# A change to a kernel

A Trainium2 kernel in raw Bass. Each change is traced through the code before it is run; then its result is given, and at the end why.

## The inputs

From the reference program:

~~~python
kernel_name = 'mk_xattn_seq_d2_seqx_r8_a01c1d'
~~~

The reference program's inputs, by name, type and shape:

~~~text
x: float32 [2, 512, 128]
ctx_768: float32 [2, 154, 96]
L0_xattn_Wq: float32 [128, 128]
L0_xattn_bq: float32 [128]
L0_xattn_Wk: float32 [96, 128]
L0_xattn_bk: float32 [128]
L0_xattn_Wv: float32 [96, 128]
L0_xattn_bv: float32 [128]
L0_xattn_Wo: float32 [128, 128]
L0_xattn_bo: float32 [128]
L0_xattn_ln_g: float32 [128]
L0_xattn_ln_b: float32 [128]
L0_xattn_W1: float32 [128, 512]
L0_xattn_b1: float32 [512]
L0_xattn_W2: float32 [512, 128]
L0_xattn_b2: float32 [128]
L1_xattn_Wq1: float32 [128, 1024]
L1_xattn_Wk1: float32 [128, 1024]
L1_xattn_Wv1: float32 [128, 1024]
L1_xattn_Wo1: float32 [1024, 128]
L1_xattn_bo1: float32 [128]
L1_xattn_Wq2: float32 [128, 1024]
L1_xattn_Wk2: float32 [96, 1024]
L1_xattn_Wv2: float32 [96, 1024]
L1_xattn_Wo2: float32 [1024, 128]
L1_xattn_bo2: float32 [128]
L1_xattn_Wp: float32 [128, 1024]
L1_xattn_bp: float32 [1024]
L1_xattn_Wf: float32 [512, 128]
L1_xattn_bf: float32 [128]
L1_xattn_g1: float32 [128]
L1_xattn_b1: float32 [128]
L1_xattn_g2: float32 [128]
L1_xattn_b2: float32 [128]
L1_xattn_g3: float32 [128]
L1_xattn_b3: float32 [128]
~~~

## The kernel

This version passes the check below. Parts that the changes do not touch are left out, as marked.

~~~python
import itertools
from contextlib import ExitStack
import concourse.bass as bass
from concourse import mybir
P = 128
D = 128
B = 2
N = 512
NT = B * N // P
TB = N // P
C = 96
S = 154
# ... lines 13 to 15 left out
H = 16
HD0 = D // H
HD = 64
INNER = H * HD
FF = 4 * D
EPS = 1e-5
NPAIR = B * H // 2
PAIRS = H // 2
NG = 2 * NPAIR
HN = N // 2
# ... lines 26 to 32 left out
COL = dict(bq0=0, bk0=4, nq0=8, nk0=9, ln_g=10, ln_b=11, b1=12, g1=16, c1=17, g2=18, c2=19, g3=20, c3=21, bp=22, low=30, bv0=31, tile=32, ones=36)
NCOL = 37
ROW = dict(bo0=0, b20=1, bo1=2, bo2=3, bf=4)
def build(nc, a, out):
    ctx = ExitStack()
    with ctx:
        def sb(name, shape, dt=F32):
            return ctx.enter_context(nc.sbuf_tensor(name, shape, dt))
        def sem(name):
            return ctx.enter_context(nc.semaphore(name))
        cols = sb("cols", [P, NCOL])
# ... lines 44 to 46 left out
        ctxT = sb("ctxT", [C, B * S + 8])
        X = sb("X", [P, NT, D])
        xnT = sb("xnT", [P, B * N])
        xh = sb("xh", [P, B * N], F32R)
        xl = sb("xl", [P, B * N], F32R)
        Wq = sb("Wq", [D, 2, INNER], F32R)
        Wk = sb("Wk", [D, 2, INNER], F32R)
        Wv = sb("Wv", [D, 2, INNER], F32R)
# ... lines 55 to 59 left out
        AT = sb("AT", [P, 8, B * N])
# ... lines 61 to 67 left out
        st6 = sb("st6", [P, TB, 6])
# ... lines 69 to 80 left out
        wo0 = work[:, 1, N // 2:N // 2 + D]
        O = psums[:, 2, :, :].rearrange("p h (t d) -> p (h t) d", d=D)
        XC = xnT[:, :].rearrange("p (t d) -> p t d", d=D)
        w1 = w12[:, 0:FF]
        w2 = w12[:, FF:2 * FF].rearrange("p (m d) -> p m d", m=4)
        Wv2 = w12[0:C, :]
        Wk2 = w12[0:C, :]
        wp = V[:, TB, :]
        wf = V[:, TB + 1, 0:FF].rearrange("p (m d) -> p m d", m=4)
        whole1 = PT[:, 0, 5:7, :], PT[:, 1, 5:7, :], PT[:, :, 7, :]
        Vflat = V[:, :, :].rearrange("p t n -> p (t n)")
        V0all = Vflat[:, 0:1280]
        V0last = O.rearrange("p t d -> p (t d)")
        V0cells = V0all.rearrange("p (k u w) -> p k u w", u=4, w=16)
        wq0 = Vflat[:, 1600:2112].rearrange("p (t n) -> p t n", t=4)
        wk0 = Vflat[0:C, 2112:2624].rearrange("p (t n) -> p t n", t=4)
        wv0 = Vflat[0:C, 2624:2752]
        maxw0 = maxw[:, :, :, :].rearrange("p b t (a g f) -> p b t a g f", a=2, g=2)
        PT1 = PT[:, :, :, :].rearrange("p a (c h) n -> p a c h n", h=2)
        def whole0(n, half):
            k = n % 3
            at = 2752 + 2664 * half + 2 * N * k
            return Vflat[:, at:at + (2 * N if k < 2 else 4 * S)]
        ST = [ctx.enter_context(nc.psum_tensor(f"ST{i}", [P, 2, N], F32)) for i in range(2)]
        PV = ctx.enter_context(nc.psum_tensor("PV", [P, N], F32))
        DEN = ctx.enter_context(nc.psum_tensor("DEN", [P, N], F32))
        M = [ctx.enter_context(nc.psum_tensor(f"M{i}", [P, N], F32)) for i in range(2)]
        ld = {k: sem(f"ld_{k}") for k in ("xT0", "xT1", "wq0", "wk0", "ctxT", "wv0", "cols", "rows", "x", "ident", "wo0", "sel",
                                          "w1", "w2", "wq1", "wk1", "wv1", "wo1", "wq2", "wk2", "wv2", "wo2", "wp", "wf")}
# ... lines 110 to 135 left out
        cp0_done = sem("cp0_done")
# ... lines 137 to 159 left out
        def pair(g):
            ph = self_att if g < NPAIR else cross_att
            return ph, g - ph.first
# ... lines 163 to 172 left out
        o_done = [sem(f"o_done{i}") for i in range(3)]
        xc_done = [sem(f"xc_done{i}") for i in range(4)]
        t_done = [sem(f"t_done{i}") for i in range(4)]
        xn_done = [sem(f"xn_done{i}") for i in range(4)]
        o_read = [sem(f"o_read{i}") for i in range(3)]
        w1_done = sem("w1_done")
        gelu_done = sem("gelu_done")
        w2_done = sem("w2_done")
        w2_read = sem("w2_read")
        resid_done = sem("resid_done")
# ... lines 183 to 193 left out
        full_done1 = [sem(f"xfull{i}_done") for i in range(3)]
        xl_done = [sem(f"xl{i}_done") for i in range(3)]
        rs_done = [sem(f"rs_done{i}") for i in range(4)]
        bias_done = [sem(f"bias_done{i}") for i in range(4)]
        act_step = sem("act_step")
        dve_step = sem("dve_step")
        pool_step = sem("pool_step")
# ... lines 201 to 207 stand in the diff
        def split_parts(n):
            b, k = n // 3, n % 3
            if k < 2:
                return Q0[:, 2 * k:2 * k + 2, b * N:(b + 1) * N], 2 * N, COL["nq0"]
            return K0[:, :, b, 0:S], 4 * S, COL["nk0"]
# ... lines 213 to 226 left out
        def second_bank(b):
            return DEN[:, :] if b == 0 else half_bank(("w2", b))
# ... lines 229 to 234 left out
        def rows_of(b, half=None):
# ... lines 236 to 240 left out
        def _(pe):
# ... lines 242 to 250 left out
            def claim_m(freed=None, count=0):
# ... lines 252 to 254 left out
                if freed is None:
                    m_count[0] += 1
                    freed, count = m_free, m_count[0]
                    max_bank.append(k % 2)
# ... lines 259 to 264 stand in the diff
                return claim_m(freed, count)[:, :]
            def loaded(*keys):
                for key in keys:
                    if key not in seen:
                        seen.add(key)
                        pe.wait_ge(ld[key], 16)
            def hold(count, dst):
                for _ in range(count):
                    pe.matmul(dst[:, 0:N // 2], zeros, work[:, 1, 0:N // 2], start=True, stop=True)
# ... lines 274 to 294 left out
            def values0():
# ... lines 296 to 298 left out
                for b in range(B):
                    k = b * S
                    pe.matmul(u[:, b * D:(b + 1) * D], ctxT[:, k:k + S1], wv0, start=True, stop=True)
                    for g in range(4):
                        at, w = slice(2 * D + 32 * b, 2 * D + 32 * b + 32), slice(32 * g, 32 * g + 32)
# ... lines 304 to 310 left out
            def maxima0(n, *units):
                pe.wait_ge(split_done[n // TB], 3)
                if wide0(n):
                    for k in units:
                        u = claim(("m0", n, k), m0_free, TB * n + k + 1)
                        for v in range(2):
                            for a in range(2):
                                ins = scores_max0(u[:, a], n, 2 * (k // 2) + v, 2 * (k % 2) + a)
                        ins.then_inc(m0_full, 1)
                else:
                    for k in units[::2]:
                        m = claim_m(), claim_m()
                        for v in range(2):
                            for a in range(2):
                                ins = scores_max0(m[a], n, 2 * (k // 4) + v, k % 4 + a)
                                if v == 1:
                                    ins.then_inc(m_full, 1)
            def turn0(n):
                if wide0(n):
                    loaded("ident")
                    pe.wait_ge(m0_free, TB * (n + 1))
                    m = claim(("turn0", n), less0, n + 1)[:, 0, :]
                else:
                    pe.wait_ge(m_free, m_count[0])
                    turn0_bank[n] = len(m_uses) % 2
                    m = claim_m(less0, n + 1)
                for qt in range(TB):
                    ins = pe.transpose(m[:, qt * P:(qt + 1) * P], maxw[:, n % 2, qt, :], ident[:, :])
                ins.then_inc(t0_full, 1)
            def scores0(n, *units):
                b, t = n // TB, n % TB
                q = slice(b * N, (b + 1) * N)
                for u in units:
# ... lines 344 to 351 left out
                    elif b == 0:
# ... lines 353 to 356 left out
                        else:
                            pe.wait_ge(cp0_done, 1)
# ... lines 359 to 370 left out
            def weigh0(n, c):
# ... lines 372 to 375 left out
                    pe.wait_ge(full_done, 6)
                if n == 2 and c == 0:
                    pe.wait_ge(exp0_done, scores0_count(2, 4))
# ... lines 379 to 385 stand in the diff
                        pe.matmul(half0_bank[t // 2][32 * g:32 * g + 32, :], V0all[:, at:at + 32], PT0[:, n % 2, g, :],
                                  start=(t % 2 == 0), stop=False)
                else:
                    if n == 0:
                        pe.wait_ge(v0_last, 5)
                    at = (b * TB + t) * P
                    pe.matmul(half0_bank[t // 2][:, :], V0last[:, at:at + P], PT0[:, n % 2, 4, :],
                              start=False, stop=(t % 2 == 1)).then_inc(pv0_done, 1)
            def to_queries0(b, s):
                pe.wait_ge(cp0_done, 2 * b + s + 1)
                u = claim(("n0", b, s), mul0_done, 2 * b + s + 1)
                for qt in range(TB):
                    at = b * N + qt * P
                    ins = pe.transpose(u[:, 0, qt * P:(qt + 1) * P], AT[:, 5 + s, at:at + P], ident[:, :])
                ins.then_inc(tn0_full, 1)
            def back0(b):
                pe.wait_ge(mul0_done, 2 * b + 2)
                u = claim_half(("b0", b), norm0_done, b + 1, b == 1)
                for qt in range(TB):
                    at = b * N + qt * P
                    ins = pe.transpose(u[:, qt * P:(qt + 1) * P], AT[:, 7, at:at + P], ident[:, :])
                ins.then_inc(back0_full, 1)
# ... lines 408 to 421 stand in the diff
            def hidden(b):
                loaded("w1")
                pe.wait_ge(xn_done[0], b + 1)
                for n in (2 * b, 2 * b + 1):
# ... lines 426 to 457 stand in the diff
            queries0(0)
            queries0(1)
            loaded("ctxT", "wk0")
# ... lines 461 to 473 left out
            for n in range(TB):
# ... lines 475 to 483 left out
                else:
                    pe.wait_ge(full_done, 6)
                    hold(HOLD0, PV)
                scores0(n, 2)
                maxima0(n + 1, 3)
                scores0(n, 3)
# ... lines 490 to 531 stand in the diff
                return ins
            def values(n, t):
                r = P if n == 0 else SC
                if n == 0:
                    pe.wait_ge(split_w["v1"], 1)
                    pe.wait_ge(xl_done[0], t // TB + 1)
                u = claim(("v", n, t), va_done[n], t + 1)
                k = slice(t * r, (t + 1) * r)
                for v in range(2):
                    c = slice(v * N, (v + 1) * N)
                    if n == 0:
                        ins = three(u[:, v, :], (xh[:, k], xl[:, k]), (Wv[:, 0, c], Wv[:, 1, c]))
# ... lines 544 to 550 stand in the diff
                    if ph is self_att:
                        pe.wait_ge(split_w["q1"], 1)
                        pe.wait_ge(split_w["k1"], 1)
                    else:
# ... lines 555 to 571 stand in the diff
                    pe.wait_ge(ph.hi, i + 1)
                r = R[:, g % 3, 0]
                m = claim_m()
                for qt, at in ((c, 0),) if ph is self_att else ((2 * c, 0), (2 * c + 1, S)):
                    ins = pe.matmul(m[:, at:at + ph.NK], r[head(h), 0, qt * P:(qt + 1) * P], r[head(h), 1, 0:ph.NK],
                                    start=True, stop=True)
                ins.then_inc(m_full, 1)
            def scores_max(g, c):
                for h in range(2):
                    head_max(g, c, h)
# ... lines 582 to 585 left out
            def scores(g, c, unit=None, at=(4, 4)):
# ... lines 587 to 595 left out
                for n in range(5 if unit is not None else 4):
                    for h in range(2):
# ... lines 598 to 600 left out
                        part = n - (unit is not None and n > at[h])
# ... lines 602 to 688 left out
            def out_last(half):
                pe.wait_ge(norm_done, 12 + 2 * (half + 1))
                pe.wait_ge(glu_done, 3)
                for t in range(TB // 2):
                    at = N + HN * half + t * P
# ... lines 694 to 696 left out
                ins.then_inc(o_done[2], 1)
            def turn_last(half):
                pe.wait_ge(xc_done[3], half + 2)
                first, count = rows_of(1, half)
# ... lines 701 to 703 left out
            def gated_last(half, k):
                pe.wait_ge(xn_done[3], half + 2)
                pe.wait_ge(xl_done[2], half + 2)
                u = claim(("wpl", half, k), glu_done, TB + 4 * half + 2 * (k + 1))
                for v in range(2):
                    for w in range(2):
                        at = (FF if v == 0 else 0) + (2 * k + w) * P
# ... lines 711 to 713 left out
            def last_product(dst, first, count):
                for t in range(count):
                    at = (first + t) * P
                    for m in range(4):
# ... lines 718 to 731 stand in the diff
                ph, i = pair(g)
                if g + 1 == NG:
                    beside = {}
                elif ph is cross_att:
# ... lines 736 to 815 left out
        def _(sp):
            def load(key, dst, src):
                sp.dma_start(dst, src).then_inc(ld[key], 16)
# ... lines 819 to 827 left out
            sp.wait_ge(warm_set, 1)
            load("wo0", wo0, a["wo0"].rearrange("p o d -> p (o d)"))
            load("sel", selflat, a["sel"])
            load("x", X[:, :, :], a["x"].rearrange("b (t p) d -> p (b t) d", p=P))
            load("w1", w1, a["w1"])
            load("w2", w2, a["w2"].rearrange("(m p) d -> p m d", p=P))
# ... lines 834 to 840 stand in the diff
            sp.wait_ge(split_w["q2"], 1)
            load("wk2", Wk2, a["wk2"])
            sp.wait_ge(self_att.pv, NPAIR)
            load("wp", wp, a["wp"])
            load("wf", wf, a["wf"].rearrange("(m p) d -> p m d", p=P))
            sp.wait_ge(o_done[1], B)
# ... lines 847 to 849 left out
            for k, (first, count) in enumerate(stores):
                sp.wait_ge(y_done, k + 1)
                b, t = first // TB, first % TB
                sp.dma_start(y[:, b, t:t + count], X[:, first:first + count, :]).then_inc(stored, 16)
            sp.wait_ge(stored, 16 * len(stores))
        @block.gpsimd
        def _(pool):
# ... lines 857 to 861 left out
            pool.memset(ctxT[:, B * S:B * S + 8], 0.0).then_inc(pad_zero, 1)
# ... lines 863 to 886 left out
            def diagonal_values0():
# ... lines 888 to 891 left out
                for g in range(4):
                    r = slice(32 * g, 32 * g + S2)
                    pool.tensor_copy(cells[r, :, 32 * g:32 * g + 32],
                                     V0all[r, 1024:1280].rearrange("p (n w) -> p n w", w=32)).then_inc(v0_last, 1)
                pool.wait_ge(v0_last, 5)
            pool.wait_ge(k0d_zero, B)
            diagonal0(0)
            for n in range(3, 6):
# ... lines 900 to 904 left out
                pool.tensor_tensor(dst, whole0(n, 1).rearrange("p (t k) -> p t k", k=w),
                                   whole0(n, 0).rearrange("p (t k) -> p t k", k=w), ALU.add).then_inc(split_done[1], 1)
# ... lines 907 to 912 left out
            def split_weights(key, w, whole):
                pool.wait_ge(ld["w" + key], 16)
                lead, trail = (w[:, k, :].rearrange("p (a n) -> p a n", a=2) for k in range(2))
                link(pool.tensor_copy(lead, whole))
                pool.tensor_tensor(trail, whole, lead.bitcast(F32), ALU.subtract).then_inc(split_w[key], 1)
            for k, key in enumerate(("q1", "k1", "v1")):
# ... lines 919 to 925 stand in the diff
            def add_bias(n, name, b, half=None):
                if n == 1:
                    pool.wait_ge(xc_done[1], b + 1)
                first, count = rows_of(b, half)
                for t in range(first, first + count):
# ... lines 931 to 983 left out
        def _(act):
# ... lines 985 to 1015 left out
            def exponentials0(n, *units):
                for u in units:
                    act.wait_ge(st0_done, scores0_count(n, u))
                    if n >= 2 and u == 0:
                        act.wait_ge(pv0_done, n - 1)
                    if n < TB:
                        src = M[scores0_bank[n, u]] if u < 4 else last0_bank(n)
                        ins = act.activation(PT0[:, n % 2, u, :], src[:, :], ACT.Exp, scale=HD0 ** -0.5)
                    elif u < 2:
                        ins = act.activation(PT0[:, n % 2, 2 * u:2 * u + 2, :], bank(("s0", n, u))[:, :, :], ACT.Exp,
                                             scale=HD0 ** -0.5)
                    else:
                        ins = act.activation(PT0[:, n % 2, 4, :], bank(("s0", n, u))[:, 0, :], ACT.Exp, scale=HD0 ** -0.5)
                    ins.then_inc(exp0_done, 1)
            def values0():
# ... lines 1031 to 1033 left out
                for b in range(B):
                    act.activation(V0cells[:, 8 * b:8 * b + 8, ::3, 0:HD0],
                                   u[:, b * D:(b + 1) * D].rearrange("p (k t e) -> p k t e", t=2, e=HD0), ACT.Copy)
                    at = 2 * D + 32 * b
# ... lines 1038 to 1040 left out
            def copy_half0(b, s):
                act.wait_ge(pv0_done, TB * b + 2 * s + 2)
                act.activation(AT[:, 5 + s, b * N:(b + 1) * N], half0_bank[s][:, :], ACT.Copy).then_inc(cp0_done, 1)
            def values_bias0(b):
                act.wait_ge(back0_full, b + 1)
                act.activation(AT[:, 4, b * N:(b + 1) * N], half_bank(("b0", b)), ACT.Identity,
# ... lines 1047 to 1055 stand in the diff
            def root(n, b):
                act.wait_ge(var_done[n], b + 1)
                link(act.activation(lnv[:, :, :], mv[:, :, 1:2], ACT.Ln))
                act.activation(rstd[:, :, :], lnv[:, :, :], ACT.Exp, scale=-0.5).then_inc(rs_done[n], 1)
            def scale_features(n, b):
                g, c = ((COL["ln_g"], COL["ln_b"]), (COL["g1"], COL["c1"]), (COL["g2"], COL["c2"]), (COL["g3"], COL["c3"]))[n]
# ... lines 1062 to 1072 stand in the diff
                act.activation(V[0:r, t, :].rearrange("p (u n) -> p u n", u=2), bank(("v", n, t))[0:r], ACT.Copy).then_inc(va_done[n], 1)
            def leading(g):
                ph, i = pair(g)
                act.wait_ge(ph.proj, i + 1)
                u = bank(("proj", g))
                if ph.NK == N:
                    ins = act.activation(R[:, g % 3, 0], u[:, :, :], ACT.Copy)
                else:
                    act.activation(R[:, g % 3, 0, 0], u[:, 0, :], ACT.Copy)
                    ins = act.activation(R[:, g % 3, 0, 1, 0:ph.NK], u[:, 1, 0:ph.NK], ACT.Copy)
                ins.then_inc(ph.hi, 1)
            def exponentials(g, c):
# ... lines 1085 to 1090 left out
                act.activation(PT1[0:ph.KC, g % 2, c], bank(("st", g, c))[0:ph.KC, :, :],
                               ACT.Exp, scale=HD ** -0.5).then_inc(ph.exp, 1)
            def weighted(g):
# ... lines 1094 to 1096 left out
                act.activation(AT[:, j, b * N:(b + 1) * N], PV[:, :], ACT.Copy).then_inc(ph.pvs, 1)
            def inverse_guess(k):
                act.wait_ge((self_att, cross_att)[k // B].den, PAIRS // 2 * (k % B + 1))
                if k >= 1:
                    act.wait_ge(recw_done, k)
                link(act.activation(work[:, 1, :], DEN[:, :], ACT.Ln))
# ... lines 1103 to 1112 stand in the diff
                        scale_features(2, 1)
                    if g >= 1 and g != 22:
                        weighted(g - 1)
                    if g == 2:
                        root(0, 1)
# ... lines 1118 to 1152 left out
            def gate(n):
                act.wait_ge(wp_done, n + 1)
                act.activation(PT[:, 0, 4 + n, :], gated_bank(n)[0], ACT.Gelu,
                               bias=cols[:, COL["bp"] + 4 + n:COL["bp"] + 5 + n]).then_inc(gate_done, 1)
# ... lines 1157 to 1162 left out
            def scale_last(half):
                act.wait_ge(t_done[3], half + 2)
                for dst, done in ((xnT[:, queries_of(half)], full_done1[2]), (xh[:, queries_of(half)], xn_done[3])):
                    act.activation(dst, M[half][:, 0:HN], ACT.Identity, scale=cols[:, COL["g3"]:COL["g3"] + 1],
                                   bias=cols[:, COL["c3"]:COL["c3"] + 1]).then_inc(done, 1)
            def leading_weights(key, dst, whole):
                act.wait_ge(ld["wq2" if key == "q2" else "wp"], 16)
                act.wait_ge(*((v_done[0], NT) if key == "q2" else (self_att.proj, NPAIR)))
                act.activation(dst[:, 0, :], whole, ACT.Copy).then_inc(high_w[key], 1)
            def gates_last(half, k):
                act.wait_ge(wp_done, TB + 2 * half + k + 1)
                for w in range(2):
                    m = 2 * k + w
                    act.activation(PT[:, 1, 4 + m, HN * half:HN * (half + 1)], bank(("wpl", half, k))[:, 0, HN * w:HN * (w + 1)],
                                   ACT.Gelu, bias=cols[:, COL["bp"] + 4 + m:COL["bp"] + 5 + m]).then_inc(gate_done, 1)
# ... lines 1178 to 1190 left out
                    copy_half0(0, 0)
            copy_half0(0, 1)
            exponentials0(4, 0)
# ... lines 1194 to 1209 stand in the diff
            act.preload_act_table_set(exp_ln)
            inverse_guess(3)
            for n in range(1, 4):
# ... lines 1213 to 1221 left out
        def _(dve):
# ... lines 1223 to 1227 left out
            def row(name):
                return rows[:, ROW[name], :]
# ... lines 1230 to 1251 left out
            def maxima0(n, *units):
                t = n % TB
                for k in units:
                    if wide0(n):
                        dve.wait_ge(m0_full, TB * n + k + 1)
                        q = 2 * (k // 2)
                        dve.tensor_reduce(maxw0[:, n % 2, q:q + 2, k % 2, :, 24 + t].rearrange("p v a -> p a v"),
                                          bank(("m0", n, k))[:, :, 0:2 * S].rearrange("p a (v k) -> p a v k", v=2), AX, ALU.max,
                                          negate=True).then_inc(m0_free, 1)
                    else:
                        q, g = 2 * (k // 4), k % 4
                        dve.tensor_reduce(maxw0[:, n % 2, q:q + 2, g // 2, g % 2, 24 + t],
                                          take()[:, 0:2 * S].rearrange("p (v k) -> p v k", v=2), AX, ALU.max,
                                          negate=True).then_inc(m_free, 1)
            def less_maxima0(n):
                b, t = n // TB, n % TB
                dve.wait_ge(t0_full, n + 1)
                q = Q0[:, t, b * N:(b + 1) * N]
                turned = bank(("turn0", n))[:, 0, :] if wide0(n) else M[turn0_bank[n]][:, :]
                dve.tensor_tensor(q, turned, q.bitcast(F32), ALU.add).then_inc(less0, 1)
            def normalise0(b, s):
                dve.wait_ge(tn0_full, 2 * b + s + 1)
                u = bank(("n0", b, s))[:, 0, :]
                if 2 * b + s >= 2:
                    dve.wait_ge(mul0_done, 2 * b + s - 1)
                dve.reciprocal(inv0[:, s, :], u.rearrange("p (k w) -> p k w", w=16)[:, :, HD0]).then_inc(inv0_done, 1)
                dve.wait_ge(inv0_done, 2 * b + s + 1)
                dst = AT[:, 7, b * N:(b + 1) * N].rearrange("p (k t e) -> p k t e", t=4, e=HD0)[:, :, 2 * s:2 * s + 2, :]
# ... lines 1280 to 1290 stand in the diff
                link(ins)
                v = mv[:, s:s + count, 1:2]
                dve.tensor_scalar(v, v, EPS, None, ALU.add).then_inc(var_done[n], 1)
            def layernorm(n, src, b, part=None):
                first, count = rows_of(b, part)
                s = first % TB
                v, r, k = mv[:, s:s + count, 1:2], rstd[:, s:s + count, :], lnv[:, s:s + count, :]
                dve.wait_ge(rs_done[n], b + 1 + (part or 0))
                link(dve.tensor_tensor(k, r, r, ALU.mult))
                link(dve.tensor_tensor(k, k, v, ALU.mult))
                link(dve.tensor_scalar(k, k, -0.5, 1.5, ALU.mult, ALU.add))
                link(dve.tensor_tensor(r, r, k, ALU.mult))
                for t in range(count):
                    ins = dve.tensor_scalar(XC[:, first + t, :], src[:, first + t, :], mv[:, s + t, 0:1], rstd[:, s + t, 0:1],
                                            ALU.subtract, ALU.mult)
                ins.then_inc(xc_done[n], 1)
            def tiles(u):
                return u.rearrange("p (t d) -> p t d", t=TB)
# ... lines 1309 to 1328 stand in the diff
            for n in range(TB):
                less_maxima0(n)
# ... lines 1331 to 1351 stand in the diff
                dve.wait_ge(xn_done[n], count)
                k = slice(b * N, (b + 1) * N) if part is None else queries_of(part)
                dve.tensor_tensor(xl[:, k], xnT[:, k], xh[:, k].bitcast(F32), ALU.subtract).then_inc(xl_done[n - 1], 1)
            def trailing_weights(key, dst, whole):
                dve.wait_ge(high_w[key], 1)
                dve.tensor_tensor(dst[:, 1, :], whole, dst[:, 0, :].bitcast(F32), ALU.subtract).then_inc(split_w[key], 1)
# ... lines 1358 to 1369 left out
            def maxima(g, c):
                for h in range(2):
                    m = take()
                    if g < NPAIR:
                        at = HD * h + 16 * c
                        ins = dve.tensor_reduce(maxw[:, g % 2, 0, at:at + 1], m[:, :], AX, ALU.max, negate=True)
                    else:
                        at = HD * h + 32 * c
                        ins = dve.tensor_reduce(maxw[:, g % 2, 0, at:at + 32:16],
                                                m[:, 0:2 * S].rearrange("p (t k) -> p t k", t=2), AX, ALU.max, negate=True)
                    ins.then_inc(m_free, 1)
# ... lines 1381 to 1389 left out
            def inverse(k):
                dve.wait_ge(guess_done, k + 1)
                dve.tensor_tensor(work[:, 1, :], DEN[:, :], work[:, 0, :], ALU.mult).then_inc(rec_done, 1)
                dve.wait_ge(rec_done, k + 1)
                link(dve.scalar_tensor_tensor(work[:, 0, :], work[:, 1, :], -2.0, work[:, 0, :], ALU.add, ALU.mult))
            def inverse_split(k):
                link(dve.tensor_copy(recw[:, :], recs[:, :]))
                dve.scalar_tensor_tensor(recw[:, :], recw[:, :].bitcast(F32), cols[:, COL["low"]:COL["low"] + 1], recs[:, :],
                                         ALU.mult, ALU.add).then_inc(recw_done, 1)
            def normalise(k, m):
                ph, b = (self_att, cross_att)[k // B], k % B
                dve.wait_ge(spread_done, 4 * k + m + 1)
                dve.wait_ge(ph.pvs, PAIRS * b + 2 * m + 2)
                t = AT[:, 2 * m:2 * m + 2, b * N:(b + 1) * N]
                dve.tensor_tensor(t, bank(("bc", k, m))[:, :, :], t, ALU.mult).then_inc(norm_done, 1)
            def residual(n, b):
                dve.wait_ge(o_done[n], b + 1)
                dve.wait_ge(bias_done[n], b + 1)
                x = X[:, half(b), :]
                dve.tensor_tensor(x, tiles(half_bank(("o", n, b))), x, ALU.add).then_inc(o_read[n], 1)
                dve.wait_ge(o_read[n], b + 1)
# ... lines 1411 to 1423 stand in the diff
                        for k in maxima_units(g + 1):
                            maxima(g + 1, k)
# ... lines 1426 to 1520 left out
        tiles = np.zeros((k, 4, 4, 32), w.dtype)
# ... lines 1522 to 1525 left out
    cols = np.zeros((P, NCOL), x.dtype)
# ... lines 1527 to 1533 left out
    for key, name in (("ln_g", "L0_xattn_ln_g"), ("ln_b", "L0_xattn_ln_b"), ("g1", "L1_xattn_g1"), ("c1", "L1_xattn_b1"),
                      ("g2", "L1_xattn_g2"), ("c2", "L1_xattn_b2"), ("g3", "L1_xattn_g3"), ("c3", "L1_xattn_b3")):
# ... lines 1536 to 1569 left out
~~~

## The check

Each version is built for the chip and then run in the instruction-level simulator with its race detector on. The run must end, and the outputs must be finite and agree with the reference within bounds. A version can fail by a data race, a semaphore race, a deadlock, NaN or inf, wrong values, a read of memory that it has not written, or a refusal by the build. The simulator fills memory that was never written with NaN and refuses most reads of bytes that still belong to an earlier tile. The race detector takes semaphore waits and drains, with what follows from them, as order. Queue order serves between TensorE's matmuls and transposes, except in the row-tile case below; on another engine it does not order a compute instruction's write after an earlier compute instruction's read, whatever the distance. It also counts as data races, when nothing orders them, two engines on one PSUM bank and 32-partition quadrant, reads included; two matmuls from different row tiles of one tiling mode into one bank and quadrant; and two Pool instructions in which different Q7 cores both read or both write the same 16 partitions, the cores being counted from each operand's start partition. A wait on an engine's compute instruction covers its earlier compute instructions. Most reads of SBUF or PSUM bytes last written under another tensor's name are refused, padding included.

## Change 1, to the kernel above

~~~diff
--- before.py
+++ after.py
@@ -201,7 +201,10 @@
         ring, side, max_bank, turn0_bank = {}, {}, [], {}
         def bank(key):
             return ST[ring[key]]
+        apart = {("b0", 0), ("o", 0, 0), ("t", 0, 0), ("t", 1, 0)}
         def half_bank(key):
+            if key in apart:
+                return DEN[:, :]
             return M[side[key]][:, :] if key in side else ST[ring[key]][:, 0, :]
         def head(h):
             return slice(HD * h, HD * (h + 1))
@@ -259,6 +262,8 @@
                 m_uses.append((freed, count))
                 return M[k % 2]
             def claim_half(key, freed, count, among_maxima):
+                if key in apart:
+                    return half_bank(key)
                 if not among_maxima:
                     return claim(key, freed, count)[:, 0, :]
                 side[key] = len(m_uses) % 2
@@ -379,7 +384,9 @@
                 if b == 1 and t % 2 == 0 and c == 0:
                     pe.wait_ge(cp0_done, t // 2 + 1)
                 if n == 6 and c == 0:
-                    pe.wait_ge(w2_read, 1)
+                    pe.wait_ge(w2_read, TB)
+                    pe.wait_ge(xn_done[1], 1)
+                    pe.wait_ge(full_done1[0], 1)
                 if c == 0:
                     for g in range(4):
                         at = b * 512 + g * P + 32 * t
@@ -408,14 +415,13 @@
             def out0(b):
                 loaded("wo0")
                 pe.wait_ge(norm0_done, b + 1)
-                u = claim_half(("o", 0, b), o_read[0], b + 1, b == 1)
+                u = claim_half(("o", 0, b), o_read[0], TB * (b + 1), b == 1)
                 for t in range(TB):
-                    ins = pe.matmul(u[:, t * P:(t + 1) * P], AT[:, 4, (TB * b + t) * P:(TB * b + t + 1) * P], wo0,
-                                    start=True, stop=True)
-                ins.then_inc(o_done[0], 1)
+                    pe.matmul(u[:, t * P:(t + 1) * P], AT[:, 4, (TB * b + t) * P:(TB * b + t + 1) * P], wo0,
+                              start=True, stop=True).then_inc(o_done[0], 1)
             def turn(n, b, among_maxima=True):
                 pe.wait_ge(xc_done[n], b + 1)
-                u = claim_half(("t", n, b), xn_done[n], b + 1, among_maxima)
+                u = claim_half(("t", n, b), *((xn_done[n], b + 1) if n == 0 else (full_done1[n - 1], b + 1)), among_maxima)
                 for t in range(TB):
                     ins = pe.transpose(u[:, t * P:(t + 1) * P], XC[:, TB * b + t, :], ident[:, :])
                 ins.then_inc(t_done[n], 1)
@@ -426,32 +432,27 @@
                     u = claim(("w1", n), gelu_done, 2 * (n + 1))
                     for mm in range(2):
                         m = 2 * (n % 2) + mm
-                        ins = pe.matmul(u[:, mm, :], w1[:, m * P:(m + 1) * P], xnT[:, b * N:(b + 1) * N], start=True, stop=True)
-                    ins.then_inc(w1_done, 1)
+                        pe.matmul(u[:, mm, :], w1[:, m * P:(m + 1) * P], xnT[:, b * N:(b + 1) * N],
+                                  start=True, stop=True).then_inc(w1_done, 1)
                     if n == 0:
+                        maxima0(6, 2, 3)
+                    if n == 1:
                         maxima0(6, 4, 5)
-                    if n == 1:
-                        maxima0(6, 6, 7)
-                        weigh0(5, 1)
+                        scores0(5, 0)
             def second(b):
                 loaded("w2")
                 pe.wait_ge(gelu_done, 4 * (b + 1))
-                u = second_bank(b)[:, :] if b == 0 else claim_half(("w2", b), w2_read, b + 1, True)
+                u = second_bank(b)[:, :] if b == 0 else claim_half(("w2", b), w2_read, TB * (b + 1), True)
                 for t in range(TB):
                     for m in range(4):
                         ins = pe.matmul(u[:, t * P:(t + 1) * P], AT[:, m, (TB * b + t) * P:(TB * b + t + 1) * P], w2[:, m, :],
                                         start=(m == 0), stop=(m == 3))
-                        if b == 0 and 4 * t + m in (7, 9, 11, 13):
-                            k = 4 * t + m - 7
-                            if k == 0:
-                                pe.wait_ge(cp0_done, 3)
-                            hold(1, PV)
-                            maxima0(7, k, k + 1)
+                    ins.then_inc(w2_done, 1)
                     if b == 0 and t == 0:
+                        maxima0(6, 6, 7)
+                        scores0(5, 1)
+                    if b == 0 and t == 2:
                         turn0(6)
-                    if b == 0 and t == 1:
-                        scores0(6, 0, 1)
-                ins.then_inc(w2_done, 1)
             pe.wait_ge(warm_set, 1)
             hold(2, DEN)
             loaded("xT0", "wq0")
@@ -490,42 +491,37 @@
                 if n < TB - 1:
                     maxima0(n + 2, 0)
                 scores0(n, 4)
-                turn0(n + 1)
+                if n < TB - 1:
+                    turn0(n + 1)
             to_queries0(0, 0)
+            weigh0(3, 0)
             maxima0(5, 0, 1)
-            weigh0(3, 0)
+            weigh0(3, 1)
+            turn0(4)
+            to_queries0(0, 1)
+            scores0(4, 0)
             maxima0(5, 2, 3)
-            weigh0(3, 1)
-            scores0(4, 0)
-            maxima0(5, 4, 5)
-            to_queries0(0, 1)
-            hold(1, DEN)
             back0(0)
             scores0(4, 1)
+            maxima0(5, 4, 5)
+            scores0(4, 2)
+            out0(0)
             maxima0(5, 6, 7)
-            out0(0)
-            scores0(4, 2)
+            weigh0(4, 0)
+            weigh0(4, 1)
             turn0(5)
-            weigh0(4, 0)
-            hold(2, DEN)
-            scores0(5, 0, 1)
             maxima0(6, 0, 1)
-            weigh0(4, 1)
-            turn(0, 0, False)
-            maxima0(6, 2, 3)
-            weigh0(5, 0)
-            scores0(5, 2)
+            turn(0, 0)
             hidden(0)
             second(0)
-            turn0(7)
-            scores0(6, 2)
-            weigh0(6, 0)
-            scores0(7, 0)
-            weigh0(6, 1)
-            scores0(7, 1)
-            turn(1, 0, False)
-            weigh0(7, 0)
-            scores0(7, 2)
+            scores0(5, 2)
+            weigh0(5, 0)
+            maxima0(7, 0, 1)
+            weigh0(5, 1)
+            scores0(6, 0)
+            maxima0(7, 2, 3)
+            scores0(6, 1)
+            turn(1, 0)
             def three(dst, stationary, moving):
                 for n, (v, w) in enumerate(((0, 0), (1, 0), (0, 1))):
                     ins = pe.matmul(dst, stationary[v], moving[w], start=(n == 0), stop=(n == 2))
@@ -544,7 +540,7 @@
                     else:
                         ins = pe.matmul(u[0:r, v, :], ctxT[:, k], Wv2[:, c], start=True, stop=True)
                 ins.then_inc(v_done[n], 1)
-            def project(g):
+            def project_leading(g):
                 ph, i = pair(g)
                 b, j = i // PAIRS, i % PAIRS
                 if j == 0:
@@ -555,17 +551,31 @@
                         pe.wait_ge(split_w["q2"], 1)
                         loaded("wk2")
                     pe.wait_ge(xn_done[1 if ph is self_att else 2], b + 1)
-                    pe.wait_ge(xl_done[0 if ph is self_att else 1], b + 1)
                 u = claim(("proj", g), ph.lo, i + 1)
                 k, n = slice(j * P, (j + 1) * P), slice(b * N, (b + 1) * N)
-                x = xh[:, n], xl[:, n]
                 wq = Wq if ph is self_att else Wv
-                three(u[:, 0, :], (wq[:, 0, k], wq[:, 1, k]), x)
+                for v in range(2):
+                    pe.matmul(u[:, 0, :], wq[:, v, k], xh[:, n], start=(v == 0), stop=False)
                 if ph is self_att:
-                    ins = three(u[:, 1, :], (Wk[:, 0, k], Wk[:, 1, k]), x)
+                    for v in range(2):
+                        pe.matmul(u[:, 1, :], Wk[:, v, k], xh[:, n], start=(v == 0), stop=False)
                 else:
-                    ins = pe.matmul(u[:, 1, 0:S], Wk2[:, k], ctxT[:, b * S:(b + 1) * S], start=True, stop=True)
+                    pe.matmul(u[:, 1, 0:S], Wk2[:, k], ctxT[:, b * S:(b + 1) * S], start=True, stop=True)
+            def project_trailing(g):
+                ph, i = pair(g)
+                b, j = i // PAIRS, i % PAIRS
+                if j == 0:
+                    pe.wait_ge(xl_done[0 if ph is self_att else 1], b + 1)
+                u = bank(("proj", g))
+                k, n = slice(j * P, (j + 1) * P), slice(b * N, (b + 1) * N)
+                wq = Wq if ph is self_att else Wv
+                ins = pe.matmul(u[:, 0, :], wq[:, 0, k], xl[:, n], start=False, stop=True)
+                if ph is self_att:
+                    ins = pe.matmul(u[:, 1, :], Wk[:, 0, k], xl[:, n], start=False, stop=True)
                 ins.then_inc(ph.proj, 1)
+            def project(g):
+                project_leading(g)
+                project_trailing(g)
             def head_max(g, c, h):
                 ph, i = pair(g)
                 if c == 0 and h == 0:
@@ -718,14 +728,30 @@
                         ins = pe.matmul(dst[:, t * P:(t + 1) * P], AT[:, m, at:at + P], wf[:, m, :], start=(m == 0), stop=(m == 3))
                 ins.then_inc(wf_done, 1)
             def start_attention():
-                project(0)
+                project_leading(0)
+                maxima0(7, 4, 5)
+                project_trailing(0)
+                maxima0(7, 6, 7)
+                weigh0(6, 0)
+                scores0(6, 2)
+                turn0(7)
+                scores_max(0, 0)
+                values(0, 0)
+                scores0(7, 0)
+                weigh0(6, 1)
+                scores_max(0, 1)
+                scores0(7, 1)
+                values(0, 1)
+                weigh0(7, 0)
+                scores0(7, 2)
+                scores_max(0, 2)
+                project(1)
+                values(0, 2)
                 weigh0(7, 1)
-                project(1)
-                for c in range(TB):
-                    scores_max(0, c)
-                    values(0, c)
-                    if c in (1, 2):
-                        to_queries0(1, c - 1)
+                scores_max(0, 3)
+                to_queries0(1, 0)
+                values(0, 3)
+                to_queries0(1, 1)
                 pe.wait_ge(consts_set, 1)
                 turn_pair(0)
             def all_scores(g):
@@ -834,7 +860,7 @@
             for k, key in enumerate(("wq1", "wk1", "wv1")):
                 load(key, whole1[k], a[key].rearrange("p (a n) -> p a n", a=2))
             load("wo1", Wo[:, :, :], a["wo1"].rearrange("(j p) d -> p j d", p=P))
-            sp.wait_ge(w2_done, B)
+            sp.wait_ge(w2_done, TB * B)
             load("wv2", Wv2, a["wv2"])
             sp.wait_ge(v_done[1], TB)
             load("wq2", w12[:, :], a["wq2"])
@@ -919,7 +945,7 @@
                 split_weights(key, (Wq, Wk, Wv)[k], whole1[k])
                 pool.wait_ge(split_w[key], 1)
             def add_first(b):
-                pool.wait_ge(o_read[0], b + 1)
+                pool.wait_ge(o_read[0], TB * (b + 1))
                 x = X[:, TB * b:TB * (b + 1), :]
                 pool.tensor_tensor(x, x, O[:, TB * b:TB * (b + 1), :], ALU.add).then_inc(resid_done, 1)
             add_first(0)
@@ -1047,9 +1073,9 @@
                                bias=cols[:, COL["bv0"]:COL["bv0"] + 1]).then_inc(norm0_done, 1)
             def gelus(b):
                 for n in (2 * b, 2 * b + 1):
-                    act.wait_ge(w1_done, n + 1)
                     for mm in range(2):
                         m = 2 * (n % 2) + mm
+                        act.wait_ge(w1_done, 2 * n + mm + 1)
                         act.activation(AT[:, m, b * N:(b + 1) * N], bank(("w1", n))[:, mm, :], ACT.Gelu,
                                        bias=cols[:, COL["b1"] + m:COL["b1"] + m + 1]).then_inc(gelu_done, 1)
                 act.preload_act_table_set(exp_ln)
@@ -1062,11 +1088,11 @@
                 turned = half_bank(("t", n, b))
                 act.wait_ge(t_done[n], b + 1)
                 k = slice(b * N, (b + 1) * N)
+                act.activation(xnT[:, k] if n == 0 else xh[:, k], turned, ACT.Identity,
+                               scale=cols[:, g:g + 1], bias=cols[:, c:c + 1]).then_inc(xn_done[n], 1)
                 if n > 0:
                     act.activation(xnT[:, k], turned, ACT.Identity,
                                    scale=cols[:, g:g + 1], bias=cols[:, c:c + 1]).then_inc(full_done1[n - 1], 1)
-                act.activation(xnT[:, k] if n == 0 else xh[:, k], turned, ACT.Identity,
-                               scale=cols[:, g:g + 1], bias=cols[:, c:c + 1]).then_inc(xn_done[n], 1)
             def values(n, t):
                 r = P if n == 0 else SC
                 act.wait_ge(v_done[n], t + 1)
@@ -1103,10 +1129,15 @@
                 act.activation(work[:, 0, :], work[:, 1, :], ACT.Exp, scale=-1.0).then_inc(guess_done, 1)
             def attention():
                 leading(0)
+                exponentials0(6, 2)
+                values(0, 0)
+                exponentials0(7, 0, 1)
+                values(0, 1)
+                exponentials0(7, 2)
+                leading(1)
+                values(0, 2)
                 copy_half0(1, 1)
-                leading(1)
-                for t in range(TB):
-                    values(0, t)
+                values(0, 3)
                 for g in range(NG):
                     ph, i = pair(g)
                     if g == 22:
@@ -1194,16 +1225,14 @@
             values_bias0(0)
             exponentials0(4, 1, 2)
             root(0, 0)
-            exponentials0(5, 0, 1)
             scale_features(0, 0)
-            exponentials0(5, 2)
             gelus(0)
+            exponentials0(5, 0, 1, 2)
+            root(1, 0)
+            exponentials0(6, 0)
+            scale_features(1, 0)
             copy_half0(1, 0)
-            exponentials0(6, 0, 1, 2)
-            root(1, 0)
-            exponentials0(7, 0, 1)
-            scale_features(1, 0)
-            exponentials0(7, 2)
+            exponentials0(6, 1)
             attention()
             gate(0)
             weighted(NG - 1)
@@ -1280,11 +1309,12 @@
                 dve.tensor_tensor(dst, u.rearrange("p (k t w) -> p k t w", t=2, w=16)[:, :, :, 0:HD0],
                                   inv0[:, s, :].rearrange("p (k t) -> p k t", t=2).unsqueeze(3).to_broadcast([P, 16, 2, HD0]),
                                   ALU.mult).then_inc(mul0_done, 1)
-            def statistics(n, src, b, part=None):
+            def statistics(n, src, b, part=None, behind=False):
                 first, count = rows_of(b, part)
                 s = first % TB
                 for t in range(count):
-                    ins = dve.bn_stats(st6[:, s + t, :], src[:, first + t, :])
+                    if not behind or t == count - 1:
+                        ins = dve.bn_stats(st6[:, s + t, :], src[:, first + t, :])
                 link(ins)
                 for t in range(count):
                     ins = dve.bn_aggr(mv[:, s + t, :], st6[:, s + t, :])
@@ -1309,20 +1339,31 @@
             def half(b):
                 return slice(TB * b, TB * (b + 1))
             def first_out(b):
-                dve.wait_ge(o_done[0], b + 1)
                 u = tiles(half_bank(("o", 0, b)))
                 for t in range(TB):
-                    ins = dve.tensor_tensor(O[:, TB * b + t, :], u[:, t, :], row("bo0"), ALU.add)
-                ins.then_inc(o_read[0], 1)
-                dve.wait_ge(o_read[0], b + 1)
-                statistics(0, O, b)
+                    dve.wait_ge(o_done[0], TB * b + t + 1)
+                    dve.tensor_tensor(O[:, TB * b + t, :], u[:, t, :], row("bo0"), ALU.add).then_inc(o_read[0], 1)
+                    if t > 0:
+                        dve.wait_ge(o_read[0], TB * b + t)
+                        dve.bn_stats(st6[:, t - 1, :], O[:, TB * b + t - 1, :])
+                dve.wait_ge(o_read[0], TB * (b + 1))
+                statistics(0, O, b, behind=True)
+            def second_tile(b, t):
+                if t == 0:
+                    dve.wait_ge(resid_done, b + 1)
+                dve.wait_ge(w2_done, TB * b + t + 1)
+                x = X[:, TB * b + t, :]
+                dve.tensor_tensor(x, tiles(second_bank(b))[:, t, :], x, ALU.add).then_inc(w2_read, 1)
+                if t > 0:
+                    dve.wait_ge(w2_read, TB * b + t)
+                    dve.bn_stats(st6[:, t - 1, :], X[:, TB * b + t - 1, :])
             def second_out(b):
-                dve.wait_ge(w2_done, b + 1)
-                dve.wait_ge(resid_done, b + 1)
-                x = X[:, half(b), :]
-                dve.tensor_tensor(x, tiles(second_bank(b)), x, ALU.add).then_inc(w2_read, 1)
-                dve.wait_ge(w2_read, b + 1)
-                statistics(1, X, b)
+                for t in range(TB):
+                    second_tile(b, t)
+                second_statistics(b)
+            def second_statistics(b):
+                dve.wait_ge(w2_read, TB * (b + 1))
+                statistics(1, X, b, behind=True)
             dve.wait_ge(maxw_zero, 1)
             maxima0(0, 0, 1, 2, 3)
             maxima0(1, 0)
@@ -1331,21 +1372,27 @@
                 maxima0(n + 1, 1, 2, 3)
                 if n < TB - 1:
                     maxima0(n + 2, 0)
+            normalise0(0, 0)
+            maxima0(5, 0, 1)
             less_maxima0(4)
-            normalise0(0, 0)
-            maxima0(5, 0, 1, 2, 3, 4, 5)
             normalise0(0, 1)
-            maxima0(5, 6, 7)
+            maxima0(5, 2, 3, 4, 5)
             dve.wait_ge(ld["rows"], 16)
             first_out(0)
+            maxima0(5, 6, 7)
+            layernorm(0, O, 0)
             less_maxima0(5)
-            layernorm(0, O, 0)
-            maxima0(6, 0, 1, 2, 3, 4, 5, 6, 7)
+            maxima0(6, 0, 1, 2, 3, 4, 5)
+            second_tile(0, 0)
+            maxima0(6, 6, 7)
+            second_tile(0, 1)
+            second_tile(0, 2)
             less_maxima0(6)
-            maxima0(7, 0, 1, 2, 3, 4, 5, 6, 7)
-            second_out(0)
-            less_maxima0(7)
+            second_tile(0, 3)
+            second_statistics(0)
+            maxima0(7, 0, 1)
             layernorm(1, X, 0)
+            maxima0(7, 2, 3)
             def trailing_features(n, b, part=None):
                 count = b + 1 + (part or 0)
                 dve.wait_ge(full_done1[n - 1], count)
@@ -1411,13 +1458,16 @@
                 statistics(n + 1, X, b)
             def attention():
                 trailing_features(1, 0)
+                maxima0(7, 4, 5, 6, 7)
                 trailing(0)
+                less_maxima0(7)
                 maxima(0, 0)
+                maxima(0, 1)
+                maxima(0, 2)
                 trailing(1)
-                for c in range(1, TB):
-                    maxima(0, c)
-                    if c >= 2:
-                        normalise0(1, c - 2)
+                maxima(0, 3)
+                normalise0(1, 0)
+                normalise0(1, 1)
                 maxima_rows(0)
                 for g in range(NG):
                     if g + 1 < NG:
~~~

### Trace

1. The hunks, in order.
- `apart`, `half_bank`, `claim_half`: the keys ("b0",0), ("o",0,0), ("t",0,0), ("t",1,0) move from the `ST`/`M` ring to `DEN`, with no claim wait.
- `weigh0`, n == 6: waits `w2_read` 4, `xn_done[1]` 1, `full_done1[0]` 1.
- `out0`: one `o_done[0]` increment per tile; `turn` frees on another semaphore for n > 0.
- `hidden`: `w1_done` per `mm`. `second`: `w2_done` per tile, other work interleaved.
- PE order for n = 3 to 7; `project` split into leading and trailing; `start_attention` interleaved.
- SP waits `w2_done` TB*B; Pool `add_first` waits TB*(b+1).
- ACT: `gelus` waits per `mm`; `scale_features` writes `xh` before `xnT`; new order.
- DVE: `first_out` and `second_tile` work per tile with `bn_stats` trailing; new order.

2. `DEN` as a shared bank: does an earlier user of it remain live at `back0(0)`? The n == 6 wait on `w2_read` indicates that `half0_bank[1]` is the bank used by `second(0)`, which is `DEN`; its assignment is left out. For b = 0, `copy_half0(0, 1)` reads it and increments `cp0_done` to 2. `to_queries0(0,1)` waits `cp0_done` 2, and `back0(0)` waits `mul0_done` 2, which follows that transpose. The old contents are read before `back0` writes.

3. The chain after it on `DEN`. `values_bias0(0)` reads the bank and increments `norm0_done`; `out0(0)` waits `norm0_done` 1. `turn(0,0)` waits `xc_done[0]` 1, which DVE reaches only after `o_read[0]` 4. `second(0)` waits `gelu_done` 4, behind `hidden(0)`, itself behind `xn_done[0]`. `turn(1,0)` waits `xc_done[1]` 1, behind `w2_read` 4. `weigh0(6,0)` waits for both ACT reads of the turned tile. Between phases the hand-overs close.

4. Inside `out0(0)`: can PE write `DEN` while DVE reads it? The bank is [128, 512] fp32, 2 KiB per partition, exactly one PSUM bank. The new PE code is `pe.matmul(u[:, t * P:(t + 1) * P], ...).then_inc(o_done[0], 1)` for t = 0 to 3, with nothing between the four matmuls. The new DVE code is `dve.wait_ge(o_done[0], TB * b + t + 1)` and then `dve.tensor_tensor(O[:, TB * b + t, :], u[:, t, :], row("bo0"), ALU.add)`.
At b = 0, t = 0, DVE waits `o_done[0]` >= 1, met when matmul 0 completes. It then reads columns 0:128 of `DEN` on all 128 partitions. PE's matmul 1 writes columns 128:256 of the same bank on the same partitions. Matmul 1 waits on nothing from DVE: `o_read[0]` is only awaited by Pool, DVE and later claims.
At t = 1, DVE has `o_done[0]` >= 2, with matmuls 2 and 3 unordered against its read. At t = 3 the wait is 4 and everything is written, so only that last read is clean.
The columns are disjoint, but the Trainium skill's PSUM page states that two engines on one bank and quadrant collide whatever the address, and the check counts that as a data race. The old code waited for the one increment on the last matmul, covering all four. That order is gone.

5. Is this point reached, or does a deadlock come first? PE order: `to_queries0(0,0)`, `weigh0(3,0)`, `maxima0(5,0,1)`, `weigh0(3,1)`, `turn0(4)`, `to_queries0(0,1)`, `scores0(4,0)`, `maxima0(5,2,3)`, `back0(0)`, `scores0(4,1)`, `maxima0(5,4,5)`, `scores0(4,2)`, `out0(0)`. DVE order: `normalise0(0,0)`, `maxima0(5,0,1)`, `less_maxima0(4)`, `normalise0(0,1)`, `maxima0(5,2,3,4,5)`, `first_out(0)`. These orders agree: each DVE item is produced by PE before PE needs its result. ACT runs `copy_half0(0,1)`, `exponentials0(4,0)`, `values_bias0(0)`; `scores0(4,0)` is issued before `back0`, so `norm0_done` arrives. No cycle shows in the printed lines up to `out0(0)`.

6. `second(0)` has the same shape. `ins.then_inc(w2_done, 1)` after each tile, and `second_tile(0, 0)` waits `w2_done` 1 and reads `DEN` columns 0:128 while PE goes on. Between tiles 0 and 1 PE issues `maxima0(6, 6, 7)` and `scores0(5, 1)`. Does a wait there order the read? DVE runs `second_tile(0,0)` before `maxima0(6,6,7)`, and PE's claims for those units can wait only for earlier `m_free` counts as far as printed. For tiles 1 and 2 nothing at all lies between: DVE's `second_tile(0,1)` is met at `w2_done` 2 and PE's tile 2 matmuls follow directly. Another unordered pair on one bank.
For b = 1, `second_out` and `first_out` repeat the pattern on the `M` or `ST` bank.

7. `hidden` by comparison: `u[:, mm, :]` of `ST` [P, 2, N] fp32 puts each `mm` in its own 2 KiB bank. ACT waiting `w1_done` 2n+1 and reading `mm` = 0 while PE writes `mm` = 1 touches different banks, so that part is clean.

8. `behind=True`: `bn_stats` for rows 0 to 2 run inside the loop at t = 1 to 3, after `wait_ge(o_read[0], TB*b+t)`, and `statistics` does only row 3. All four `st6` rows are written before `bn_aggr`; `link(ins)`, whose body is left out, sits on the last one.

9. `project_leading` opens groups with `start=(v == 0)` in two separate banks of the `ST` tile, and `project_trailing` closes them with `stop=True`. The interleaved `maxima0(7, 4, 5)` between them uses `M` if narrow, as its eight units suggest. The sum is the same three terms. Counts for SP (8) and Pool (4, 8) match the per-tile increments.

10. Weighing: the pair in `out0(0)`/`first_out(0)` is unordered on every schedule and is met first; the `second(0)` pair comes later. Values and semaphore counts seem sound, so the forecast is a data race by PSUM bank conflict on `DEN`, PE matmul t+1 against the DVE read of tile t.

Verdict before the run: it fails with a data race (chance of passing: 4 in 100).

### Result

The version failed with a data race.

~~~text
PsumBankConflict: PSUM bank conflict (core 0): DVE READ(DEN) and the earlier PE WRITE(DEN) both use PSUM bank 5, partitions 0-31, and nothing orders them: the earlier instruction is PE instruction #207 and engine DVE is only synchronized with PE instructions through #204.
Prior Instruction I-381 :  PE Matmult out=[dt.float32@DEN_set+384:[[512, 128], [1, 128]]] in=[dt.float32@work_set+768:[[1024, 128], [1, 128]], dt.float32@AT_set+4480:[[8192, 128], [1, 128]]] start_tensor_calc=True stop_tensor_calc=True tile_size=(128, 128) tile_position=(0, 0)  update:S[o_done0]++1
Current Instruction I-4450 : DVE TensorTensor wait:S[o_done0]>=1 out=[dt.float32@psums_set+2048:[[3072, 128], [1, 128]]] in=[dt.float32@DEN_set:[[512, 128], [1, 128]], dt.float32@rows_set:[[640, 128], [1, 128]]] op=AluOpType.add  update:S[o_read0]++1
~~~

## Trying a fix

Step 4 found this fault: `o_done0` >= 1 covers PE #204, tile 0, while #207 writes tile 3 at `DEN_set+384` in bank 5. Step 6 adds `w2_done`. Both reads need all four tiles; for b = 0, `maxima0(6, 6, 7)` must then precede `second_tile(0, 0)`.

~~~diff
--- before.py
+++ after.py
@@ -1341,6 +1341,6 @@
             def first_out(b):
                 u = tiles(half_bank(("o", 0, b)))
+                dve.wait_ge(o_done[0], TB * (b + 1))
                 for t in range(TB):
-                    dve.wait_ge(o_done[0], TB * b + t + 1)
                     dve.tensor_tensor(O[:, TB * b + t, :], u[:, t, :], row("bo0"), ALU.add).then_inc(o_read[0], 1)
                     if t > 0:
@@ -1352,5 +1352,5 @@
                 if t == 0:
                     dve.wait_ge(resid_done, b + 1)
-                dve.wait_ge(w2_done, TB * b + t + 1)
+                    dve.wait_ge(w2_done, TB * (b + 1))
                 x = X[:, TB * b + t, :]
                 dve.tensor_tensor(x, tiles(second_bank(b))[:, t, :], x, ALU.add).then_inc(w2_read, 1)
@@ -1384,6 +1384,6 @@
             less_maxima0(5)
             maxima0(6, 0, 1, 2, 3, 4, 5)
+            maxima0(6, 6, 7)
             second_tile(0, 0)
-            maxima0(6, 6, 7)
             second_tile(0, 1)
             second_tile(0, 2)
~~~

DVE reads either product only after its fourth tile. The new risk is a deadlock in `second(0)`: `turn0(6)` waits for the maxima of units 6 and 7 before PE can finish tile 3. The swap lets DVE free them first, and `less_maxima0(6)` is not needed before tile 3. For b = 1 the waits cover the same instructions as before the change. The wide reordering may still hide another fault behind left-out lines. Chance of passing: 77 in 100.

The patched version gave wrong values.

~~~text
output 0 (2, 512, 128): relative error 4.360e-01 (under 2e-2 is asked for); farthest at (1, 403, 46): -13.299394607543945 for 0.7037853002548218
~~~

### A second try, on top of the first

The run shows the first fault gone; another that it hid now shows. `V0all` is `Vflat[:, 0:1280]`, and with `INNER` = 1024 ACT's `values(0, 0)` fills `Vflat[:, 0:1024]`. `weigh0(7, 0)` reads from offsets 512 + 128g + 96, up to column 1023. The change's `attention` puts `values(0, 0)` before `exponentials0(7, 0, 1)`, whose results `weigh0(7, 0)` needs, so PE reads new values in an ordered way: batch 1 is wrong with no race. The error at batch 1 fits. The write must follow that last read. Merely delaying ACT would likely hold an `ST` bank that `scores0(7, ...)` needs, so the values move on PE too; `v_done[0]` then carries the order. The other values follow to keep `v_done` and `va_done` in sequence.

~~~diff
--- before.py
+++ after.py
@@ -737,16 +737,16 @@
                 turn0(7)
                 scores_max(0, 0)
-                values(0, 0)
                 scores0(7, 0)
                 weigh0(6, 1)
                 scores_max(0, 1)
                 scores0(7, 1)
-                values(0, 1)
                 weigh0(7, 0)
                 scores0(7, 2)
+                values(0, 0)
                 scores_max(0, 2)
                 project(1)
+                values(0, 1)
+                weigh0(7, 1)
                 values(0, 2)
-                weigh0(7, 1)
                 scores_max(0, 3)
                 to_queries0(1, 0)
@@ -1131,11 +1131,11 @@
                 leading(0)
                 exponentials0(6, 2)
+                exponentials0(7, 0, 1)
+                exponentials0(7, 2)
                 values(0, 0)
-                exponentials0(7, 0, 1)
+                leading(1)
                 values(0, 1)
-                exponentials0(7, 2)
-                leading(1)
+                copy_half0(1, 1)
                 values(0, 2)
-                copy_half0(1, 1)
                 values(0, 3)
                 for g in range(NG):
~~~

`values(0, 0)` on ACT now waits for a product that PE issues after `weigh0(7, 0)`, so columns 0 to 1023 are replaced only after their last use. PE and ACT keep one common order, and `scores_max(0, 2)` still precedes `project(1)`, as DVE's `trailing(1)` needs, so no deadlock is expected. The main risk is another overlay behind left-out lines, such as `Q0` or `K0` beside the early `leading(0)`. Chance of passing: 74 in 100.

The patched version passed the check.

The pass confirms the two repairs together: whole products before DVE reads, and `V0all` intact until `weigh0(7, 0)`. The patched version was not run on a chip. Both faults are cured, at the price of the per-tile overlap of PE and DVE in `out0` and `second`, and of the earlier place of `values`. The per-tile increments of `o_done[0]` and `w2_done` remain but free no read early. The reason for moving PE's calls rests on left-out claim code, and that move was not tested alone.

## Why change 1 failed

Two rules decide the case. The first is in the check's terms and on the Trainium skill's PSUM page: two engines on one bank and quadrant, with nothing to order them, conflict whatever the address. The unchanged kernel raised `o_done[0]` and `w2_done` only after the last matmul, which kept each read behind every write.

The second is that storage seen through two views may be refilled only after the old view's last read. `V` and `V0all` share bytes. A race detector does not help where the order is complete but wrong: the refill is ordered before the read, and the matmul takes the new values. The unchanged PE code issued `values(0, c)` after `weigh0(7, 1)`, so ACT's wait on `v_done[0]` kept the write late.

A chip could be harmed by the first: the same page measured a TensorE write against a VectorE read at disjoint columns, raising `PSUM_COLLISION` with mostly wrong reads. No run on a chip shows whether these two overlap in time there. The second is a fault of program order and needs no overlap in time.

The trace in hindsight. Steps 4 and 6 hold for the bank conflict, and the forecast named it. Only the `DEN` pair of `out0(0)` was reported; the pair in `second(0)` was not, and the patched version orders both.

Step 10's "Values and semaphore counts seem sound" is false for the values. With the bank conflict closed, the run ended with wrong values, the farthest of them in batch 1. Step 1 lists "`start_attention` interleaved" and ACT's "new order", but no step follows the bytes of `V` through them: `V[:, 0, :]` covers columns 0 to 1023 of `Vflat`, and `weigh0` for batch 1 reads columns 512 to 1023.

The runs settle step 5's doubt as far as the reported pair. Step 2's bank for `half0_bank[1]` and step 9's "narrow" units rest on left-out lines. So does the wait of `weigh0(7, 0)` for the exponentials it reads, which makes the wrong order complete.

To carry over. When a change splits one completion increment into one per tile so that another engine can read early, check whether the tiles share a PSUM bank and quadrant. Disjoint columns of one bank and quadrant still conflict when nothing orders the read and the next write, whereas tiles in separate banks or quadrants do not. When it also moves a write earlier, list every view of the bytes written and find the last read through each: a read ordered after the wrong write raises no race, only wrong values.
